# A change to a kernel

A Trainium2 kernel in Tile. Each change is traced through the code before it is run; then its result is given, and at the end why.

## The inputs

The reference program's inputs, by name, type and shape:

~~~text
x: float32 [64, 32, 512]
cond_128: float32 [64, 128]
fside_S_0: float32 [32]
L0_cond_W0: float32 [128, 128]
L0_cond_b0: float32 [128]
L0_cond_W1: float32 [128, 128]
L0_cond_b1: float32 [128]
L0_cond_W2: float32 [128, 8]
L0_cond_b2: float32 [8]
L0_cond_weight: float32 [8, 32, 32, 1]
L0_cond_bias_k: float32 [8, 32]
L0_attn_in_proj_w: float32 [10304, 512]
L0_attn_conv_weight: float32 [6144, 4]
L0_attn_conv_bias: float32 [6144]
L0_attn_dt_bias: float32 [64]
L0_attn_A_log: float32 [64]
L0_attn_D: float32 [64]
L0_attn_norm_weight: float32 [4096]
L0_attn_out_proj_w: float32 [512, 4096]
L0_cond2_weight: float32 [32, 8, 9]
L0_cond2_c_weight: float32 [32, 128]
L0_ffn_weight: float32 [512, 512]
L0_ffn_bias: float32 [512]
L0_ffn_centroids: float32 [64, 512]
L0_ffn_assignments: int32 [512]
~~~

## The kernel

This version passes the check below.

~~~python
from contextlib import ExitStack
import concourse.bass as bass
import concourse.tile as tile
from concourse import mybir
from concourse._compat import with_exitstack
F32 = mybir.dt.float32
F32R = mybir.dt.float32r
BF16 = mybir.dt.bfloat16
AF = mybir.ActivationFunctionType
ALU = mybir.AluOpType
AX = mybir.AxisListType
PSUM = bass.MemoryType.PSUM
DRAM = bass.MemoryType.DRAM
P = 128
NB = 64
L = 32
DM = 512
NG = 8
HPG = 8
NT = 4
TOK = 512
NBG = 4
KC = 4
EPS = 1e-05
THRESHOLD = 0.01
INV_TEMPERATURE = 10.0
@with_exitstack
def mamba_block_kernel(
    ctx: ExitStack,
    tc: tile.TileContext,
    x_in, pack1, pack2, wk, win, wdt, wout, tw, wf, bf, cent, asg, cl_in, out,
):
    nc = tc.nc
    const = ctx.enter_context(tc.tile_pool(name="const", bufs=1))
    dram = ctx.enter_context(tc.tile_pool(name="dram", bufs=1, space=DRAM))
    x1_d = [dram.tile([16, L, DM], F32, tag=f"x1_{t}", name=f"x1_{t}") for t in range(NT)]
    wsp_d = [
        dram.tile([P, 2, KC, P], F32, tag=f"wsp_{n}", name=f"wsp_{n}") for n in range(10 * NG)
    ]
    wos_d = [dram.tile([P, 2, KC, DM], F32, tag=f"wos_{g}", name=f"wos_{g}") for g in range(NG)]
    da_d = [dram.tile([P, 256], F32, tag=f"da_{t}", name=f"da_{t}") for t in range(NT)]
    PACK1 = (("condT", NB), ("w0", P), ("w1", P), ("w2", 8), ("b2", 8), ("b0", 1), ("b1", 1))
    PACK2 = (
        ("ident", P), ("cw", P), ("convw", 192), ("convb", 48), ("dsk", 32), ("nw", 32),
        ("same", L), ("pick", 8), ("bk", L), ("dtb", 1), ("alog", 1), ("fs", 1),
    )
    def packed(ap, fields, name, eng):
        n = sum(f[1] for f in fields)
        t = const.tile([P, n], F32, tag=name, name=name)
        eng.dma_start(out=t, in_=ap)
        r, at = {}, 0
        for k, m in fields:
            r[k] = t[:, at : at + m]
            at += m
        return r
    k1 = packed(pack1, PACK1, "pack1", nc.sync)
    ones = const.tile([P, P], F32, tag="ones", name="ones")
    nc.vector.memset(ones, 1.0)
    warm = const.tile([P, 1], F32, tag="warm", name="warm")
    nc.scalar.activation(warm, ones[:, 0:1], AF.Gelu)
    mhalf = const.tile([P, NBG], F32, tag="mhalf", name="mhalf")
    nc.vector.memset(mhalf, -0.5)
    main = ExitStack()
    sb = main.enter_context(tc.tile_pool(name="sb", bufs=1))
    ps = main.enter_context(tc.tile_pool(name="ps", bufs=1, space=PSUM))
    def bank(name, rows=P, cols=TOK):
        return ps.tile([rows, cols], F32, tag="mm", name=name, bufs=7)
    abd = const.tile([P, NBG, P], F32, tag="abd", name="abd")
    nc.vector.memset(abd, 0.0)
    bbd = const.tile([P, NBG, P], F32, tag="bbd", name="bbd")
    nc.vector.memset(bbd, 0.0)
    wk_s = const.tile([P, L, 8], F32, tag="wk_s", name="wk_s")
    nc.sync.dma_start(out=wk_s, in_=wk)
    acc_of = {}
    def load_acc(T):
        acc = sb.tile([P, NBG, DM], F32, tag="acc", name=f"acc{T}", bufs=2)
        nc.sync.dma_start(
            out=acc,
            in_=x_in[16 * T : 16 * T + 16].rearrange("(g b) s d -> (b s) g d", g=NBG),
        )
        acc_of[T] = acc
    load_acc(0)
    k2 = packed(pack2, PACK2, "pack2", nc.sync)
    ident, same, bk_s = k2["ident"], k2["same"], k2["bk"]
    convw_s = k2["convw"].rearrange("p (c k) -> p c k", k=4)
    convb_s, nw_s = k2["convb"], k2["nw"]
    xw = const.tile([P, NG, 4, 4], F32, tag="xw", name="xw")
    xb = const.tile([P, NG, 4], F32, tag="xb", name="xb")
    xd = const.tile([P, NG, 2], F32, tag="xd", name="xd")
    skip = const.tile([P, NG, 2, L], F32, tag="skip", name="skip")
    dta = const.tile([P, 2], F32, tag="dta", name="dta")
    wdt_s = sb.tile([P, KC, P], F32, tag="raw", name="wdt_s", bufs=4)
    nc.sync.dma_start(out=wdt_s, in_=wdt)
    h1_ps = ps.tile([P, NB], F32, tag="gs", name="h1_ps", bufs=1)
    nc.tensor.matmul(h1_ps, lhsT=k1["w0"], rhs=k1["condT"], start=True, stop=True)
    h1 = const.tile([P, NB], F32, tag="h1", name="h1")
    nc.scalar.activation(h1, h1_ps, AF.Gelu, bias=k1["b0"])
    h2_ps = ps.tile([P, NB], F32, tag="gs", name="h2_ps", bufs=1)
    nc.tensor.matmul(h2_ps, lhsT=k1["w1"], rhs=h1, start=True, stop=True)
    h2 = const.tile([P, NB], F32, tag="h2", name="h2")
    nc.scalar.activation(h2, h2_ps, AF.Gelu, bias=k1["b1"])
    agg_of = {}
    def attend(T):
        h2r = sb.tile([P, 16, L], F32, tag="y", name=f"h2r{T}", bufs=3)
        nc.vector.tensor_copy(
            h2r, h2[:, 16 * T : 16 * T + 16].unsqueeze(2).to_broadcast([P, 16, L])
        )
        lg_ps = bank(f"lg_ps{T}", P, 32).rearrange("p (g k) -> p g k", g=NBG)
        for bg in range(NBG):
            nc.tensor.matmul(
                lg_ps[:, bg, :],
                lhsT=h2r[:, 4 * bg : 4 * bg + 4, :].rearrange("p b i -> p (b i)"),
                rhs=k1["w2"],
                start=True,
                stop=True,
            )
        full = [P, NBG, 8]
        lg = sb.tile(full, F32, tag="lg", name=f"lg{T}", bufs=1)
        nc.vector.tensor_tensor(lg, lg_ps, k1["b2"].unsqueeze(1).to_broadcast(full), ALU.add)
        mx = sb.tile([P, NBG], F32, tag="mx", name=f"mx{T}", bufs=2)
        nc.vector.tensor_reduce(mx, lg, AX.X, ALU.max)
        nc.vector.tensor_tensor(lg, lg, mx.unsqueeze(2).to_broadcast(full), ALU.subtract)
        att = sb.tile(full, F32, tag="att", name=f"att{T}", bufs=1)
        nc.scalar.activation(att, lg, AF.Exp)
        sm = sb.tile([P, NBG], F32, tag="sm", name=f"sm{T}", bufs=2)
        nc.vector.tensor_reduce(sm, att, AX.X, ALU.add)
        nc.vector.reciprocal(sm, sm)
        nc.vector.tensor_tensor(att, att, sm.unsqueeze(2).to_broadcast(full), ALU.mult)
        agg = sb.tile([P, NBG, L], F32, tag="agg", name=f"agg{T}", bufs=1)
        nc.vector.tensor_tensor(lg, att, k2["pick"].unsqueeze(1).to_broadcast(full), ALU.mult)
        asel = sb.tile([P, NBG], F32, tag="asel", name=f"asel{T}", bufs=1)
        nc.vector.tensor_reduce(asel, lg, AX.X, ALU.add)
        tmps = {}
        for bg in (3, 0, 1, 2):
            tmp = sb.tile([P, L, 8], F32, tag="aggt", name=f"aggt{T}_{bg}", bufs=2)
            (nc.gpsimd if bg == 3 else nc.vector).tensor_tensor(
                tmp, wk_s, att[:, bg, :].unsqueeze(1).to_broadcast([P, L, 8]), ALU.mult
            )
            tmps[bg] = tmp
            if bg < 3:
                nc.vector.tensor_reduce(agg[:, bg, :], tmp, AX.X, ALU.add)
        agg_of[T] = nc.vector.tensor_reduce(agg[:, 3, :], tmps[3], AX.X, ALU.add).ins
        for q in range(4):
            r = slice(32 * q, 32 * q + 32)
            nc.scalar.copy(abd[r, :, r], agg[r])
            nc.gpsimd.tensor_tensor(
                bbd[r, :, r],
                asel[r].unsqueeze(2).to_broadcast([32, NBG, L]),
                bk_s[r, :].unsqueeze(1).to_broadcast([32, NBG, L]),
                ALU.mult,
            )
    def mm_split(o, a_hi, a_lo, b_hi, b_lo, n):
        last = 3 * n - 1
        j = 0
        for a, b in ((a_hi, b_hi), (a_lo, b_hi), (a_hi, b_lo)):
            for k in range(n):
                nc.tensor.matmul(o, lhsT=a(k), rhs=b(k), start=j == 0, stop=j == last)
                j += 1
    hid_of, cast_of = {}, {}
    def cond(T):
        acc = acc_of[T]
        hid = sb.tile([P, 2, KC, TOK], F32R, tag="hid", name=f"hid{T}", bufs=2)
        hid_hi, hid_lo = hid[:, 0], hid[:, 1]
        hid_of[T] = (hid_hi, hid_lo)
        for k in range(KC):
            h_ps = bank(f"h_ps{T}_{k}")
            for bg in range(NBG):
                nc.tensor.matmul(
                    h_ps[:, 128 * bg : 128 * bg + 128],
                    lhsT=acc[:, bg, 128 * k : 128 * k + 128],
                    rhs=abd[:, bg, :],
                    start=True,
                    stop=True,
                )
            if k == 0:
                b_ps = bank(f"b_ps{T}")
                nc.tensor.matmul(
                    b_ps, lhsT=ones, rhs=bbd.rearrange("p g t -> p (g t)"), start=True, stop=True
                )
                cb_t = sb.tile([P, TOK], F32, tag="y", name=f"cb{T}", bufs=3)
                nc.scalar.copy(cb_t, b_ps)
            h_sb = sb.tile([P, TOK], F32, tag="y", name=f"h_sb{T}_{k}", bufs=3)
            nc.vector.tensor_tensor(h_sb, h_ps, cb_t, ALU.add)
            cast_of[T] = nc.scalar.copy(hid_hi[:, k, :], h_sb).ins
            nc.vector.tensor_tensor(
                hid_lo[:, k, :], h_sb, hid_hi[:, k, :].bitcast(F32), ALU.subtract
            )
            yield
    ctxT = const.tile([P, NB], F32, tag="ctxT", name="ctxT")
    wdt_hi = const.tile([P, 2, KC, P], F32R, tag="wdt_hi", name="wdt_hi")
    wdt_lo = const.tile([P, 2, KC, P], F32R, tag="wdt_lo", name="wdt_lo")
    e1 = const.tile([P, 1], F32, tag="e1", name="e1")
    e2 = const.tile([P, 1], F32, tag="e2", name="e2")
    def setup_x():
        cwx = k2["convw"][:, 0:128].rearrange("p (g q k) -> p q g k", q=4, k=4)
        cbx = convb_s[:, 0:32].rearrange("p (g q) -> p q g", q=4)
        cdx = k2["dsk"].rearrange("p (g q) -> p q g", q=4)
        for q in range(4):
            r = slice(32 * q, 32 * q + 32)
            for c in range(4):
                a = slice(32 * c, 32 * c + 32)
                nc.gpsimd.tensor_copy(xw[r, :, c, :], cwx[a, q])
                nc.gpsimd.tensor_copy(xb[r, :, c], cbx[a, q])
            for f in range(2):
                nc.gpsimd.tensor_copy(xd[r, :, f], cdx[64 * f : 64 * f + 32, q])
        for f in range(2):
            nc.gpsimd.tensor_tensor(
                skip[:, :, f, :],
                xd[:, :, f].unsqueeze(2).to_broadcast([P, NG, L]),
                same.unsqueeze(1).to_broadcast([P, NG, L]),
                ALU.mult,
            )
    def setup_rest():
        at = sum(w for _, w in PACK2[:-3])
        for q in range(4):
            for hh in range(2):
                for f in range(2):
                    r = 32 * q + 16 * hh + 8 * f
                    nc.sync.dma_start(
                        out=dta[r : r + 8], in_=pack2[2 * q + f : 64 : 8, at : at + 2]
                    )
        wz = sb.tile([P, 2, KC, P], F32, tag="dt", name="wz", bufs=1)
        nc.vector.memset(wz, 0.0)
        wv = wdt_s[:, :, 0:64].rearrange("p k (g q f) -> p f k q g", q=4, f=2)
        for hh in range(2):
            dst = wz[:, hh].rearrange("p k (q h f g) -> p h f k q g", q=4, h=2, f=2)
            for f in range(2):
                nc.vector.tensor_copy(dst[:, hh, f], wv[:, f])
        nc.scalar.copy(wdt_hi, wz)
        nc.vector.tensor_tensor(wdt_lo, wz, wdt_hi.bitcast(F32), ALU.subtract)
        ac = const.tile([P, 2], F32, tag="ac", name="ac")
        nc.vector.tensor_scalar(ac[:, 0:1], dta[:, 1:2], 88.0, None, ALU.min)
        nc.vector.tensor_scalar(ac[:, 1:2], dta[:, 1:2], 88.0, 0.0, ALU.subtract, ALU.max)
        nc.vector.tensor_scalar(ac[:, 1:2], ac[:, 1:2], 80.0, None, ALU.min)
        nc.scalar.activation(e1, ac[:, 0:1], AF.Exp)
        nc.scalar.activation(e2, ac[:, 1:2], AF.Exp)
        ct_ps = ps.tile([P, NB], F32, tag="gs", name="ct_ps", bufs=1)
        nc.tensor.matmul(ct_ps, lhsT=k2["cw"], rhs=k1["condT"], start=True, stop=True)
        nc.vector.tensor_scalar(ctxT, ct_ps, k2["fs"], None, ALU.add)
    dtt_of, m_of = {}, {}
    def dt_mm(T):
        hid_hi, hid_lo = hid_of[T]
        d_ps = bank(f"d_ps{T}")[:, 0:256]
        n = 0
        for a, b in ((wdt_hi, hid_hi), (wdt_lo, hid_hi), (wdt_hi, hid_lo)):
            for hh in range(2):
                for k in range(KC):
                    nc.tensor.matmul(
                        d_ps, lhsT=a[:, hh, k, :], rhs=b[:, k, 256 * hh : 256 * hh + 256],
                        start=n == 0, stop=n == 23,
                    )
                    n += 1
        return d_ps
    def dt_stage(T):
        d_ps = dt_mm(T)
        w = sb.tile([P, 5, 256], F32, tag="dt", name=f"dt{T}", bufs=1)
        v, e, s, q, m = (w[:, n] for n in range(5))
        nc.vector.tensor_scalar(v, d_ps, dta[:, 0:1], None, ALU.add)
        nc.scalar.activation(e, v, AF.Abs)
        nc.scalar.activation(e, e, AF.Exp, scale=-1.0)
        yield
        nc.vector.tensor_scalar(s, e, 2.0, None, ALU.add)
        nc.vector.reciprocal(s, s)
        nc.vector.tensor_tensor(s, s, e, ALU.mult)
        nc.vector.tensor_tensor(e, s, s, ALU.mult)
        yield
        nc.vector.tensor_scalar(q, e, 1.0 / 15.0, None, ALU.mult)
        for c in (13.0, 11.0, 9.0, 7.0, 5.0, 3.0):
            nc.vector.scalar_tensor_tensor(q, q, 1.0 / c, e, ALU.add, ALU.mult)
            if c in (11.0, 5.0):
                yield
        nc.vector.scalar_tensor_tensor(q, q, 1.0, s, ALU.add, ALU.mult)
        nc.vector.tensor_scalar(v, v, 0.0, None, ALU.max)
        yield
        nc.vector.scalar_tensor_tensor(v, q, 2.0, v, ALU.mult, ALU.add)
        nc.vector.tensor_scalar(m, v, e1, 1.0e4, ALU.mult, ALU.min)
        nc.vector.tensor_scalar(m, m, e2, 200.0, ALU.mult, ALU.min)
        nc.scalar.activation(m, m, AF.Exp, scale=-1.0)
        nc.vector.memset(m.rearrange("h (b t) -> h b t", t=L)[:, :, 0:1], 0.0)
        m_of[T] = m
        dtt = sb.tile([P, 8, L], F32, tag="dtt", name=f"dtt{T}", bufs=2)
        nc.vector.transpose(dtt.rearrange("p b j -> p (b j)"), v)
        dtt_of[T] = dtt.rearrange("p b (h g) -> p h b g", h=4)
        yield
    def da_store(T):
        nc.sync.dma_start(out=da_d[T], in_=m_of.pop(T))
    ORDER = [("B", 0), ("C", 0), ("x", 0), ("z", 0), ("x", 1), ("z", 1),
             ("x", 2), ("z", 2), ("x", 3), ("z", 3)]
    def chunk_id(g, kind, c):
        if kind == "z":
            return 4 * g + c
        if kind == "x":
            return 32 + 4 * g + c
        return (64 if kind == "B" else 72) + g
    raws = {}
    splits = {}
    def w_tile(n):
        return sb.tile([P, 2, KC, P], F32R, tag="wsp", name=f"wsp{n}", bufs=7)
    def w_load(n):
        i, c = divmod(n, 10)
        if i >= NT * NG:
            return
        if i >= NG:
            w = w_tile(n)
            nc.sync.dma_start(out=w.bitcast(F32), in_=wsp_d[n % (10 * NG)])
            splits[n] = w
            return
        w = sb.tile([P, KC, P], F32, tag="raw", name=f"w{n}", bufs=4)
        kind, k = ORDER[c]
        if kind == "x":
            for q in range(4):
                nc.sync.dma_start(
                    out=w[:, :, 32 * q : 32 * q + 32],
                    in_=win[32 + 4 * i + q][:, :, 32 * k : 32 * k + 32],
                )
        else:
            nc.sync.dma_start(out=w, in_=win[chunk_id(i, kind, k)])
        raws[n] = w
    ahead = [0]
    def w_ahead(n):
        while ahead[0] <= n + (5 if ahead[0] < 10 * NG else 6):
            w_load(ahead[0])
            ahead[0] += 1
    def w_split(n):
        if n >= NG * 10:
            return
        w = raws.pop(n)
        t = w_tile(n)
        nc.scalar.copy(t[:, 0], w)
        nc.gpsimd.tensor_tensor(t[:, 1], w, t[:, 0].bitcast(F32), ALU.subtract)
        splits[n] = t
    keep = []
    state = {}
    def chunk(i, c):
        n = 10 * i + c
        g = i % NG
        kind, k = ORDER[c]
        st = state[i]
        w_ahead(n)
        with tc.issue_after(cast_of[0]):
            w_split(n + 3)
        for m, t in keep:
            nc.sync.dma_start(out=wsp_d[m], in_=t.bitcast(F32))
        keep.clear()
        w2 = splits.pop(n)
        if i < NG:
            keep.append((n, w2))
        hi, lo = w2[:, 0], w2[:, 1]
        hid_hi, hid_lo = hid_of[i // NG]
        o = bank(f"mm{n}")
        mm_split(
            o,
            lambda q: hi[:, q, :],
            lambda q: lo[:, q, :],
            lambda q: hid_hi[:, q, :],
            lambda q: hid_lo[:, q, :],
            KC,
        )
        tag, bufs = {"B": ("B", 2), "C": ("C", 2), "x": ("x", 4), "z": ("z", 6)}[kind]
        t = sb.tile([P, TOK], F32, tag=tag, name=f"{kind}{n}", bufs=bufs)
        if kind == "z":
            nc.scalar.activation(t, o, AF.Silu)
        else:
            if kind == "x":
                taps, bias = xw[:, g, k, :], xb[:, g, k : k + 1]
            else:
                cc = chunk_id(g, kind, k) - 32
                taps, bias = convw_s[:, cc, :], convb_s[:, cc : cc + 1]
            nc.scalar.activation(t, o, AF.Identity, bias=bias, scale=taps[:, 3:4])
            ov = o.rearrange("p (b t) -> p b t", t=L)
            tv = t.rearrange("p (b t) -> p b t", t=L)
            for d in (1, 2, 3):
                nc.vector.scalar_tensor_tensor(
                    tv[:, :, d:],
                    ov[:, :, : L - d],
                    taps[:, 3 - d : 4 - d],
                    tv[:, :, d:],
                    ALU.mult,
                    ALU.add,
                )
            nc.scalar.activation(t, t, AF.Silu)
        st[(kind, k)] = t
    def flip(i, k):
        st = state[i]
        t = st.pop(("x", k))
        if k == 0:
            st["xs"] = sb.tile([P, 16, 4, L], F32, tag="xs", name=f"xs{i}", bufs=1)
        nc.vector.transpose(st["xs"][:, :, k], t.rearrange("p (n t) -> p n t", t=L))
    def da_load(i):
        T, g = divmod(i, NG)
        da = sb.tile([P, 4, 256], F32, tag="da", name=f"da{i}", bufs=1)
        for q in range(4):
            src = da_d[T][32 * q : 32 * q + 32].rearrange("(h g) x -> g h x", g=NG)[g]
            nc.sync.dma_start(
                out=da[32 * q : 32 * q + 32], in_=src.partition_broadcast(32)
            )
        state[i]["da"] = da
    def scan(i):
        T, g = divmod(i, NG)
        st = state[i]
        src = sb.tile([P, 4, 8, L], F32, tag="src", name=f"src{i}", bufs=1)
        nc.gpsimd.tensor_tensor(
            src,
            dtt_of[T][:, :, :, g].unsqueeze(3).to_broadcast([P, 4, 8, L]),
            same.unsqueeze(1).unsqueeze(1).to_broadcast([P, 4, 8, L]),
            ALU.mult,
        )
        flat = src.rearrange("p h b t -> p (h b t)")
        nc.vector.tensor_tensor_scan(
            flat, st.pop("da").rearrange("p h x -> p (h x)"), flat, 0.0, ALU.mult, ALU.add
        )
        st["dec"] = src
    def gram(i, hh):
        st = state[i]
        if hh == 0:
            st["g_ps"] = ps.tile([P, 16, L], F32, tag="gs", name=f"g_ps{i}", bufs=1)
        b, c = st[("B", 0)], st[("C", 0)]
        for n in range(8 * hh, 8 * hh + 8):
            at = slice(32 * n, 32 * n + 32)
            for q in range(4):
                nc.tensor.matmul(
                    st["g_ps"][32 * q : 32 * q + 32, n, :],
                    lhsT=b[:, at], rhs=c[:, at], start=True, stop=True,
                )
    def decay(i):
        st = state[i]
        dec = st["dec"].rearrange("p (h f) b t -> p h f (b t)", h=2)
        gv = st.pop("g_ps").rearrange("p (h b) t -> p h (b t)", h=2)
        nc.vector.tensor_tensor(
            dec, dec, gv.unsqueeze(2).to_broadcast([P, 2, 2, 256]), ALU.mult
        )
        for f in range(2):
            d = st["dec"].rearrange("p (h f) b t -> p f h b t", h=2)[:, f]
            nc.vector.tensor_tensor(
                d,
                d,
                skip[:, i % NG, f].unsqueeze(1).unsqueeze(1).to_broadcast([P, 2, 8, L]),
                ALU.add,
            )
    def y_part(i, a, e):
        st = state[i]
        if a == 0:
            st["y"] = [bank(f"y{i}_{q}") for q in range(4)]
        for n in range(a, e):
            hh, b = divmod(n, 8)
            for f in range(2):
                for q in range(4):
                    r = slice(32 * q, 32 * q + 32)
                    nc.tensor.matmul(
                        st["y"][q][64 * f : 64 * f + 64, 32 * n : 32 * n + 32],
                        lhsT=st["xs"][r, n, 2 * f : 2 * f + 2].rearrange("p e x -> p (e x)"),
                        rhs=st["dec"][r, 2 * hh + f, b, :],
                        start=True,
                        stop=True,
                    )
    def yend(i, c):
        g = i % NG
        st = state[i]
        cc = 4 * g + c
        y = st["y"][c]
        y2 = sb.tile([P, TOK], F32, tag="y2", name=f"y2{i}_{c}", bufs=3)
        nc.scalar.activation(y2, y, AF.Square)
        z = st.pop(("z", c))
        nc.vector.scalar_tensor_tensor(
            z, y, nw_s[:, cc : cc + 1], z, ALU.mult, ALU.mult
        )
        if c == 0:
            st["y2"] = y2
            st["yhi"] = sb.tile([P, 4, TOK], F32R, tag="yhi", name=f"yhi{i}", bufs=1)
            st["ylo"] = sb.tile([P, 4, TOK], F32R, tag="ylo", name=f"ylo{i}", bufs=1)
        else:
            nc.gpsimd.tensor_tensor(y2, st["y2"], y2, ALU.add)
            st["y2"] = y2
        hi, lo = st["yhi"][:, c, :], st["ylo"][:, c, :]
        nc.scalar.copy(hi, z)
        nc.vector.tensor_tensor(lo, z, hi.bitcast(F32), ALU.subtract)
    def sumsq(i):
        st = state[i]
        ys = st.pop("y2")
        yt = sb.tile([P, 16, L], F32, tag="y2", name=f"yt{i}", bufs=3)
        nc.vector.transpose(yt.rearrange("p b c -> p (b c)"), ys)
        part = sb.tile([P, 16], F32, tag="part", name=f"part{i}", bufs=2)
        nc.vector.tensor_reduce(part, yt, AX.X, ALU.add)
        st["part"] = part
    def sumsq2(i):
        st = state[i]
        part = st.pop("part")
        s_ps = bank(f"s_ps{i}", P, NBG)
        pv = part.rearrange("p (g b) -> p b g", b=4)
        for q in range(4):
            nc.tensor.matmul(
                s_ps[32 * q : 32 * q + 32, :], lhsT=same, rhs=pv[:, q, :], start=True, stop=True
            )
        var = sb.tile([P, NBG], F32, tag="var", name=f"var{i}", bufs=2)
        nc.vector.tensor_scalar(var, s_ps, 1.0 / 512.0, EPS, ALU.mult, ALU.add)
        r = sb.tile([P, NBG], F32, tag="r", name=f"r{i}", bufs=2)
        nc.gpsimd.tensor_tensor(r, var, mhalf, ALU.pow)
        st["r"] = r
    wo_of, wo_new = {}, []
    def wo_load(i):
        T, g = divmod(i, NG)
        t = sb.tile([P, 2, 4, DM], F32R, tag="wo", name=f"wo{i}", bufs=1)
        wo_of[i] = (t[:, 0], t[:, 1])
        if T:
            for h in range(2):
                nc.sync.dma_start(out=t[:, h].bitcast(F32), in_=wos_d[g][:, h])
            return
        for k in range(4):
            w = sb.tile([P, DM], F32, tag="raw", name=f"wor{i}_{k}", bufs=4)
            nc.sync.dma_start(out=w, in_=wout[g, :, k, :])
            nc.scalar.copy(t[:, 0, k, :], w)
            nc.gpsimd.tensor_tensor(t[:, 1, k, :], w, t[:, 0, k, :].bitcast(F32), ALU.subtract)
        wo_new.append((g, t))
    def wo_store():
        for g, t in wo_new:
            nc.sync.dma_start(out=wos_d[g], in_=t.bitcast(F32))
        wo_new.clear()
    def outp(i, bg):
        T, g = divmod(i, NG)
        st = state[i]
        hi, lo = wo_of[i]
        c = slice(128 * bg, 128 * bg + 128)
        o = bank(f"o{i}_{bg}")
        mm_split(
            o,
            lambda k: st["yhi"][:, k, c],
            lambda k: st["ylo"][:, k, c],
            lambda k: hi[:, k, :],
            lambda k: lo[:, k, :],
            4,
        )
        st[("o", bg)] = o
    def outp_end(i, bg):
        T, g = divmod(i, NG)
        st = state[i]
        o = st.pop(("o", bg))
        acc = acc_of[T]
        nc.vector.scalar_tensor_tensor(
            acc[:, bg, :], o, st["r"][:, bg : bg + 1], acc[:, bg, :], ALU.mult, ALU.add
        )
        if g == NG - 1:
            nc.gpsimd.dma_start(
                out=x1_d[T][4 * bg : 4 * bg + 4].rearrange("b s d -> (b s) d"),
                in_=acc[:, bg, :],
            )
    w_ahead(-2)
    attend(0)
    w_ahead(-1)
    p_of, c2_of, ffn = {}, {}, {}
    hits = {}
    def p_load(j):
        pr = sb.tile([P, 4, 130], F32, tag="raw", name=f"pr{j}", bufs=4)
        T, jj = divmod(j, 4)
        nc.vector.memset(pr[:, :, 0:1], 0.0)
        nc.vector.memset(pr[:, :, 129:130], 0.0)
        for f in range(4):
            nc.sync.dma_start(
                out=pr[32 * f : 32 * f + 32, :, 1:129],
                in_=x1_d[T][4 * jj : 4 * jj + 4, :, 128 * f : 128 * f + 128].rearrange(
                    "b s m -> s b m"
                ),
            )
        p_of[j] = pr
    def split_load(src, shape, name, tg, bufs):
        raw = sb.tile(shape, F32, tag="raw", name=name + "r", bufs=4)
        nc.sync.dma_start(out=raw, in_=src)
        hi = sb.tile(shape, F32R, tag=tg, name=name + "h", bufs=bufs)
        lo = sb.tile(shape, F32R, tag=tg, name=name + "l", bufs=bufs)
        nc.scalar.copy(hi, raw)
        nc.gpsimd.tensor_tensor(lo, raw, hi.bitcast(F32), ALU.subtract)
        ffn[name] = (hi, lo)
    def ffn_start():
        split_load(tw, [P, 3, P], "tw", "x", 4)
        for j in range(3):
            p_load(j)
        p_split(0)
        p_split(1)
        ffn["qsel"] = const.tile([P, 16], F32, tag="qsel", name="qsel")
        ffn["ones"] = const.tile([P, P], BF16, tag="ones_b", name="ones_b")
        nc.vector.memset(ffn["ones"], 1.0)
    def p_split(j):
        pr = p_of.pop(j)
        t = sb.tile([P, 2, 4, 130], F32R, tag="wsp", name=f"ps{j}", bufs=7)
        hi, lo = t[:, 0], t[:, 1]
        nc.scalar.copy(hi, pr)
        nc.gpsimd.tensor_tensor(lo, pr, hi.bitcast(F32), ALU.subtract)
        ffn[("p", j)] = (hi, lo)
    def c2_tiles(T):
        if T < 2:
            t = sb.tile([P, 2, 4, TOK], F32R, tag="hid", name=f"c2_{T}", bufs=2)
            return t[:, 0], t[:, 1]
        tags = (("xs", 1), ("acc", 2)) if T == 2 else (("yhi", 1), ("ylo", 1))
        return tuple(
            sb.tile([P, 4, TOK], F32R, tag=tg, name=f"c2_{T}_{tg}", bufs=nb) for tg, nb in tags
        )
    def conv(j):
        if j + 3 < 16:
            p_load(j + 3)
        if j + 2 < 16:
            p_split(j + 2)
        tw_hi, tw_lo = ffn["tw"]
        hi, lo = ffn.pop(("p", j))
        o = bank(f"cv{j}").rearrange("p (b m) -> p b m", b=4)
        mm_split(
            o,
            lambda k: tw_hi[:, k, :],
            lambda k: tw_lo[:, k, :],
            lambda k: hi[:, :, k : k + 128],
            lambda k: lo[:, :, k : k + 128],
            3,
        )
        c2 = sb.tile([P, 4, P], F32, tag="BC"[j % 2], name=f"c2s{j}", bufs=2)
        nc.vector.tensor_tensor(
            c2, o, ctxT[:, 4 * j : 4 * j + 4].unsqueeze(2).to_broadcast([P, 4, P]), ALU.add
        )
        ffn[("c2", j)] = c2
    def c2_xpose(j):
        T, jj = divmod(j, 4)
        c2 = ffn.pop(("c2", j))
        if jj == 0:
            c2_of[T] = c2_tiles(T)
        o = bank(f"ctp{j}").rearrange("p (b f o) -> p b f o", b=4, f=4)
        for b in range(4):
            nc.tensor.transpose(o[:, b].rearrange("p f o -> p (f o)"), c2[:, b, :], ident)
        src = o.rearrange("p b f o -> p f b o")
        cols = slice(128 * jj, 128 * jj + 128)
        hi, lo = (t[:, :, cols].rearrange("p f (b o) -> p f b o", o=L) for t in c2_of[T])
        nc.scalar.copy(hi, src)
        nc.vector.tensor_tensor(lo, src, hi.bitcast(F32), ALU.subtract)
    def route(T):
        ct_hi, ct_lo = ffn["ct"]
        c2_hi, c2_lo = c2_of[T]
        o = bank(f"lo{T}", 64)
        mm_split(
            o,
            lambda k: ct_hi[:, k, :],
            lambda k: ct_lo[:, k, :],
            lambda k: c2_hi[:, k, :],
            lambda k: c2_lo[:, k, :],
            4,
        )
        ls = sb.tile([64, TOK], F32, tag="y2", name=f"ls{T}", bufs=3)
        nc.scalar.copy(ls, o)
        ffn[("ls", T)] = ls
    def route2(T):
        ls = ffn.pop(("ls", T))
        t_ps = ps.tile([P, NBG, 64], F32, tag="gs", name=f"lt{T}", bufs=1)
        for bg in range(NBG):
            nc.tensor.transpose(
                t_ps[:, bg, :], ls[:, 128 * bg : 128 * bg + 128], ident[:64, :64]
            )
        full = [P, NBG, 64]
        mx = sb.tile([P, NBG], F32, tag="mx", name=f"rmx{T}", bufs=2)
        nc.vector.tensor_reduce(mx, t_ps, AX.X, ALU.max)
        d = sb.tile(full, F32, tag="aggt", name=f"d{T}", bufs=2)
        nc.vector.tensor_tensor(d, t_ps, mx.unsqueeze(2).to_broadcast(full), ALU.subtract)
        nc.scalar.activation(d, d, AF.Exp, scale=INV_TEMPERATURE)
        sm = sb.tile([P, NBG], F32, tag="sm", name=f"rsm{T}", bufs=2)
        nc.vector.tensor_reduce(sm, d, AX.X, ALU.add)
        nc.vector.reciprocal(sm, sm)
        nc.vector.tensor_tensor(d, d, sm.unsqueeze(2).to_broadcast(full), ALU.mult)
        hit = sb.tile(full, BF16, tag="hit", name=f"hit{T}", bufs=4)
        nc.vector.tensor_scalar(hit, d, THRESHOLD, None, ALU.is_gt)
        nc.vector.tensor_reduce(ffn["qsel"][:, 4 * T : 4 * T + 4], hit, AX.X, ALU.max)
        hits[T] = hit
    units = [lambda j=j: conv(j) for j in range(4)]
    for j in range(16):
        units.append(lambda j=j: c2_xpose(j))
        if j < 12:
            units.append(lambda j=j: conv(j + 4))
        if j % 4 == 0 and j:
            units.append(lambda j=j: route(j // 4 - 1))
        if j % 4 == 1 and j > 1:
            units.append(lambda j=j: route2(j // 4 - 1))
    def unit(n=1):
        for _ in range(n):
            units.pop(0)()
    NI = NT * NG
    def out_step(i, bg):
        outp(i, bg)
        if bg == 0:
            sumsq2(i)
        outp_end(i, bg)
        if bg == 3:
            state.pop(i)
            wo_of.pop(i)
    order = ExitStack()
    order.enter_context(
        tc.manual_schedule(engines={mybir.EngineType.PE, mybir.EngineType.SP})
    )
    w_split(0)
    with tc.issue_after(agg_of[0]):
        setup_rest()
    for _ in cond(0):
        pass
    dt_steps = dt_stage(0)
    next(dt_steps)
    with tc.issue_after(cast_of[0]):
        w_split(1)
        w_split(2)
    setup_x()
    cond_steps = iter(())
    for i in range(NI):
        j = i - 1
        T, g = divmod(i, NG)
        state[i] = {}
        chunk(i, 0)
        if i and g == 0:
            da_store(T)
        chunk(i, 1)
        if i == 0:
            for _ in dt_steps:
                pass
        if j >= 0:
            y_part(j, 6, 11)
        chunk(i, 2)
        chunk(i, 3)
        if i:
            da_load(i)
        if j >= 0:
            y_part(j, 11, 16)
            yend(j, 0)
        chunk(i, 4)
        flip(i, 0)
        gram(i, 0)
        wo_store()
        if j >= 0:
            yend(j, 1)
        if g == 6 and T + 1 < NT:
            cond_steps = cond(T + 1)
        if g == 7 and T + 1 < NT:
            dt_steps = dt_stage(T + 1)
        chunk(i, 5)
        if i == 0:
            da_store(0)
            da_load(0)
        scan(i)
        if j >= 0:
            yend(j, 2)
        next(cond_steps, None)
        next(dt_steps, None)
        if g == 5 and T + 1 < NT:
            attend(T + 1)
            load_acc(T + 1)
        chunk(i, 6)
        flip(i, 1)
        gram(i, 1)
        if j >= 0:
            yend(j, 3)
            sumsq(j)
        decay(i)
        next(dt_steps, None)
        chunk(i, 7)
        if j >= 0:
            out_step(j, 0)
        next(cond_steps, None)
        next(dt_steps, None)
        chunk(i, 8)
        flip(i, 2)
        if j >= 0:
            out_step(j, 1)
        next(cond_steps, None)
        next(dt_steps, None)
        if i == NI - 1:
            ffn_start()
        chunk(i, 9)
        flip(i, 3)
        next(dt_steps, None)
        if j >= 0:
            out_step(j, 2)
            out_step(j, 3)
        next(cond_steps, None)
        next(dt_steps, None)
        y_part(i, 0, 6)
        wo_load(i)
    j = NI - 1
    unit(1)
    y_part(j, 6, 11)
    unit(1)
    y_part(j, 11, 16)
    for c in range(4):
        yend(j, c)
    sumsq(j)
    unit(2)
    split_load(cent, [P, 4, 64], "ct", "z", 6)
    unit(4)
    for bg in range(4):
        out_step(j, bg)
    wf_t = sb.tile([P, 2, 4, DM], F32R, tag="wo", name="wf_t", bufs=1)
    wf_hi, wf_lo = wf_t[:, 0], wf_t[:, 1]
    for k in range(4):
        unit(2)
        wr = sb.tile([P, DM], F32, tag="raw", name=f"wfr{k}", bufs=4)
        nc.sync.dma_start(out=wr, in_=wf[:, k, :])
        nc.scalar.copy(wf_hi[:, k, :], wr)
        nc.gpsimd.tensor_tensor(wf_lo[:, k, :], wr, wf_hi[:, k, :].bitcast(F32), ALU.subtract)
    asg_i = sb.tile([64, DM], mybir.dt.int32, tag="y2", name="asg_i", bufs=3)
    nc.sync.dma_start(out=asg_i, in_=asg.partition_broadcast(64))
    cl = const.tile([64, 2], F32, tag="cl", name="cl")
    nc.sync.dma_start(out=cl, in_=cl_in)
    asg_f = sb.tile([64, DM], F32, tag="y2", name="asg_f", bufs=3)
    nc.vector.tensor_copy(asg_f, asg_i)
    br = sb.tile([P, 2, DM], F32, tag="da", name="br", bufs=1)
    bias_b, rsel = br[:, 0], br[:, 1]
    nc.sync.dma_start(out=bias_b, in_=bf.partition_broadcast(P))
    unit(len(units))
    oh = sb.tile([64, DM], BF16, tag="B", name="oh", bufs=2)
    nc.vector.tensor_scalar(oh, asg_f, cl[:, 0:1], None, ALU.is_equal)
    oh2 = sb.tile([64, DM], BF16, tag="B", name="oh2", bufs=2)
    nc.vector.tensor_scalar(oh2, asg_f, cl[:, 1:2], None, ALU.is_equal)
    nc.vector.tensor_tensor(oh, oh, oh2, ALU.max)
    fo, x1t = {}, {}
    def x1_load(j):
        T, jj = divmod(j, 4)
        tg, nb = (("raw", 4), ("x", 4))[j % 2]
        x1 = sb.tile([P, DM], F32, tag=tg, name=f"x1s{j}", bufs=nb)
        nc.sync.dma_start(
            out=x1, in_=x1_d[T][4 * jj : 4 * jj + 4].rearrange("b s d -> (b s) d")
        )
        x1t[j] = x1
    def dense(j, lo=0, hi=DM):
        T, jj = divmod(j, 4)
        cols = slice(128 * jj, 128 * jj + 128)
        c2_hi, c2_lo = c2_of[T]
        o = bank(f"fo{j}_{lo}")[:, : hi - lo]
        mm_split(
            o,
            lambda k: c2_hi[:, k, cols],
            lambda k: c2_lo[:, k, cols],
            lambda k: wf_hi[:, k, lo:hi],
            lambda k: wf_lo[:, k, lo:hi],
            4,
        )
        fo[(j, lo)] = o
    for j in range(6):
        x1_load(j)
    dense(0)
    route(3)
    dense(1)
    route2(3)
    dense(2)
    cnt_ps = ps.tile([64, 2], F32, tag="gs", name="cnt_ps", bufs=1)
    for n in range(16):
        nc.tensor.matmul(
            cnt_ps, lhsT=hits[n // 4][:, n % 4, :], rhs=ffn["ones"][:, 0:2],
            start=n == 0, stop=n == 15,
        )
    csel = const.tile([64, 1], F32, tag="csel", name="csel")
    nc.vector.tensor_scalar(csel, cnt_ps[:, 0:1], 0.5, None, ALU.is_gt)
    crep = const.tile([64, P], BF16, tag="crep", name="crep")
    nc.vector.tensor_scalar(crep, ffn["ones"][:64, :], csel, None, ALU.mult)
    dense(3)
    r_ps = ps.tile([P, DM], F32, tag="gs", name="r_ps", bufs=1)
    nc.tensor.matmul(r_ps, lhsT=crep, rhs=oh, start=True, stop=True)
    nc.scalar.copy(rsel, r_ps)
    bm = sb.tile([P, DM], F32, tag="dt", name="bm", bufs=1)
    nc.vector.tensor_tensor(bm, bias_b, rsel, ALU.mult)
    def finish(j, lo=0, hi=DM):
        q = ffn["qsel"][:, j : j + 1]
        o = fo.pop((j, lo))
        x1 = x1t[j]
        nc.vector.scalar_tensor_tensor(
            x1[:, lo:hi], bm[:, lo:hi], q, x1[:, lo:hi], ALU.mult, ALU.add
        )
        d = sb.tile([P, hi - lo], F32, tag="y", name=f"fd{j}_{lo}", bufs=3)
        nc.vector.scalar_tensor_tensor(d, o, q, rsel[:, lo:hi], ALU.mult, ALU.mult)
        nc.vector.tensor_tensor(d, d, x1[:, lo:hi], ALU.add)
        nc.sync.dma_start(
            out=out[4 * j : 4 * j + 4].rearrange("b s d -> (b s) d")[:, lo:hi], in_=d
        )
    for j in range(4, 16):
        if j + 2 < 16:
            x1_load(j + 2)
        finish(j - 4)
        if j < 15:
            dense(j)
    dense(15, 0, 256)
    for j in range(12, 15):
        finish(j)
    dense(15, 256, 512)
    finish(15, 0, 256)
    finish(15, 256, 512)
    order.close()
    main.close()
_INS = ["x_in", "pack1", "pack2", "wk", "win", "wdt", "wout", "tw", "wf", "bf", "cent", "asg", "cl_in"]
def _layout(inputs):
    import numpy as np
    g = {k: np.asarray(v) for k, v in inputs.items()}
    def dperm(a, axis):
        a = np.moveaxis(a, axis, -1)
        s = a.shape
        a = a.reshape(s[:-1] + (128, 4)).swapaxes(-1, -2).reshape(s)
        return np.moveaxis(a, -1, axis)
    def col(v):
        return v.reshape(-1, 1)
    r = {}
    r["x_in"] = dperm(g["x"], 2)
    r["wk"] = np.tile(g["L0_cond_weight"][..., 0].transpose(2, 1, 0), (4, 1, 1))
    bk = np.zeros((32, 32), np.float32)
    bk[:8] = g["L0_cond_bias_k"]
    g1 = [
        g["cond_128"].T, g["L0_cond_W0"], g["L0_cond_W1"], g["L0_cond_W2"],
        np.tile(g["L0_cond_b2"], (128, 1)), col(g["L0_cond_b0"]), col(g["L0_cond_b1"]),
    ]
    r["pack1"] = np.concatenate(g1, axis=1)
    g2 = [
        np.eye(128, dtype=np.float32),
        np.tile(g["L0_cond2_c_weight"].T, (1, 4)),
        g["L0_attn_conv_weight"].reshape(48, 128, 4).transpose(1, 0, 2).reshape(128, 192),
        g["L0_attn_conv_bias"].reshape(48, 128).T,
        np.repeat(g["L0_attn_D"], 64).reshape(32, 128).T,
        g["L0_attn_norm_weight"].reshape(32, 128).T,
        np.tile(np.eye(32, dtype=np.float32), (4, 1)),
        np.tile(np.eye(32, 8, dtype=np.float32), (4, 1)),
        np.tile(bk, (4, 1)),
        col(np.tile(g["L0_attn_dt_bias"], 2)),
        col(np.tile(g["L0_attn_A_log"], 2)),
        col(np.tile(g["fside_S_0"], 4)),
    ]
    r["pack2"] = np.concatenate(g2, axis=1)
    w = dperm(g["L0_attn_in_proj_w"], 1)
    r["win"] = w[:10240].reshape(80, 128, 4, 128).transpose(0, 3, 2, 1)
    r["wdt"] = np.tile(w[10240:].reshape(64, 4, 128).transpose(2, 1, 0), (1, 1, 2))
    r["wout"] = dperm(g["L0_attn_out_proj_w"], 0).T.reshape(8, 4, 128, 512).transpose(0, 2, 1, 3)
    cw9 = g["L0_cond2_weight"]
    tw = np.zeros((4, 32, 3, 4, 32), np.float32)
    for f in range(4):
        for d in range(3):
            for f2 in range(4):
                k = 4 + 4 * (d - 1) + f - f2
                if 0 <= k < 9:
                    for q in range(4):
                        s = slice(8 * q, 8 * q + 8)
                        tw[f, s, d, f2, s] = cw9[s, :, k].T
    r["tw"] = tw.reshape(128, 3, 128)
    wf = dperm(dperm(g["L0_ffn_weight"], 0), 1)
    r["wf"] = wf.T.reshape(4, 128, 512).transpose(1, 0, 2)
    r["bf"] = dperm(g["L0_ffn_bias"], 0)
    r["cent"] = dperm(g["L0_ffn_centroids"], 1).T.reshape(4, 128, 64).transpose(1, 0, 2)
    r["asg"] = dperm(g["L0_ffn_assignments"], 0)
    c = np.arange(64, dtype=np.float32)
    r["cl_in"] = np.stack([c, np.arange(-64, 0).astype(np.float32)], axis=1)
    return {k: np.ascontiguousarray(v) for k, v in r.items()}
def kernel(**inputs):
    import numpy as _np
    import concourse.bacc as _bacc
    import concourse.tile as _tile
    from concourse import mybir as _mybir
    from concourse.bass_utils import run_bass_kernel_spmd as _run
    nc = _bacc.Bacc("TRN2", target_bir_lowering=False, num_devices=1)
    arrays, args = {}, []
    laid = _layout(inputs)
    for name in _INS:
        a = laid[name]
        arrays[f"in_{name}_dram"] = a
        args.append(
            nc.dram_tensor(f"in_{name}_dram", a.shape, _mybir.dt.from_np(a.dtype), kind="ExternalInput").ap()
        )
    args.append(
        nc.dram_tensor("out_0_dram", (64, 32, 512), _mybir.dt.from_np(_np.dtype("float32")), kind="ExternalOutput").ap()
    )
    with _tile.TileContext(nc) as tc:
        mamba_block_kernel(tc, *args)
    r = _run(nc, [arrays], core_ids=[0])
    o = r.results[0]["out_0_dram"].reshape(64, 32, 4, 128)
    return _np.ascontiguousarray(o.transpose(0, 1, 3, 2)).reshape(64, 32, 512)
~~~

## The check

Each version is built for the chip and then run in the instruction-level simulator with its race detector on. The run must end, and the outputs must be finite and agree with the reference within bounds. A version can fail by a data race, a semaphore race, a deadlock, NaN or inf, wrong values, a read of memory that it has not written, or a refusal by the build. The simulator fills memory that was never written with NaN and refuses most reads of bytes that still belong to an earlier tile. Tile gives a tile its slot at its first write; tiles of one tag take their slots in the order in which the code first writes them, while other ready work may be reordered; a deadlock over slots is found when the kernel is built.

## Change 1, to the kernel above

~~~diff
--- before.py
+++ after.py
@@ -34,6 +34,7 @@
     const = ctx.enter_context(tc.tile_pool(name="const", bufs=1))
     dram = ctx.enter_context(tc.tile_pool(name="dram", bufs=1, space=DRAM))
     x1_d = [dram.tile([16, L, DM], F32, tag=f"x1_{t}", name=f"x1_{t}") for t in range(NT)]
+    x1p_d = [dram.tile([4, P, 4, P], F32, tag=f"x1p_{t}", name=f"x1p_{t}") for t in range(NT)]
     wsp_d = [
         dram.tile([P, 2, KC, P], F32, tag=f"wsp_{n}", name=f"wsp_{n}") for n in range(10 * NG)
     ]
@@ -543,24 +544,57 @@
                 out=x1_d[T][4 * bg : 4 * bg + 4].rearrange("b s d -> (b s) d"),
                 in_=acc[:, bg, :],
             )
+            rows = x1p_d[T][bg].rearrange("(s f) b m -> b s f m", f=4)
+            for b in range(4):
+                (nc.sync if T == NT - 1 else nc.gpsimd).dma_start(
+                    out=rows[b],
+                    in_=acc[32 * b : 32 * b + 32, bg, :].rearrange("s (f m) -> s f m", f=4),
+                )
     w_ahead(-2)
     attend(0)
     w_ahead(-1)
     p_of, c2_of, ffn = {}, {}, {}
     hits = {}
     def p_load(j):
-        pr = sb.tile([P, 4, 130], F32, tag="raw", name=f"pr{j}", bufs=4)
+        pr = sb.tile([P, 4, 130], F32, tag="wsp", name=f"pr{j}", bufs=7)
         T, jj = divmod(j, 4)
         nc.vector.memset(pr[:, :, 0:1], 0.0)
         nc.vector.memset(pr[:, :, 129:130], 0.0)
-        for f in range(4):
+        nc.sync.dma_start(out=pr[:, :, 1:129], in_=x1p_d[T][jj])
+        p_of[j] = pr
+    tww = const.tile([P, 3, 32], F32, tag="tww", name="tww")
+    ctxr = const.tile([P, 16, 4], F32, tag="ctxr", name="ctxr")
+    def turned_setup():
+        twr = sb.tile([P, 3, P], F32, tag="raw", name="twr", bufs=4)
+        rows = tw.rearrange("(f s) d n -> s f (d n)", f=4)
+        for k in range(32):
             nc.sync.dma_start(
-                out=pr[32 * f : 32 * f + 32, :, 1:129],
-                in_=x1_d[T][4 * jj : 4 * jj + 4, :, 128 * f : 128 * f + 128].rearrange(
-                    "b s m -> s b m"
-                ),
-            )
-        p_of[j] = pr
+                out=twr[4 * k : 4 * k + 4].rearrange("f d n -> f (d n)"), in_=rows[k]
+            )
+        for q in range(4):
+            r = slice(32 * q, 32 * q + 32)
+            nc.gpsimd.tensor_copy(
+                tww[r].rearrange("p d (f c) -> p d f c", f=4),
+                twr[r].rearrange("p d (f o) -> p d f o", f=4)[:, :, :, 8 * q : 8 * q + 8],
+            )
+        back = sb.tile([P, 4, P], F32, tag="y", name="back", bufs=3)
+        turn = sb.tile([P, 4, P], F32, tag="y", name="turn", bufs=3)
+        by_o = ident.rearrange("p (f q c) -> p q f c", f=4, q=4)
+        by_q = ident.rearrange("p (q f c) -> p q f c", f=4, q=4)
+        for r in range(4):
+            bo = back[:, r].rearrange("p (f q c) -> p q f c", f=4, q=4)
+            bq = turn[:, r].rearrange("p (q f c) -> p q f c", f=4, q=4)
+            for q in range(4):
+                nc.gpsimd.tensor_copy(bo[:, q], by_q[:, (q + r) % 4])
+                nc.gpsimd.tensor_copy(bq[:, (q + r) % 4], by_o[:, q])
+        ffn["back"] = back
+        ct = ctxT.rearrange("p (t r b) -> p r t b", r=4, b=4)
+        cr = ctxr.rearrange("p (t r) b -> p r t b", r=4)
+        o = bank("turn_ps")[:, 0:NB].rearrange("p (r t b) -> p r t b", r=4, b=4)
+        for r in range(4):
+            nc.tensor.matmul(o[:, r], lhsT=turn[:, r], rhs=ct[:, r], start=True, stop=True)
+        for r in range(4):
+            nc.vector.tensor_copy(cr[:, r], o[:, r])
     def split_load(src, shape, name, tg, bufs):
         raw = sb.tile(shape, F32, tag="raw", name=name + "r", bufs=4)
         nc.sync.dma_start(out=raw, in_=src)
@@ -570,21 +604,11 @@
         nc.gpsimd.tensor_tensor(lo, raw, hi.bitcast(F32), ALU.subtract)
         ffn[name] = (hi, lo)
     def ffn_start():
-        split_load(tw, [P, 3, P], "tw", "x", 4)
-        for j in range(3):
-            p_load(j)
-        p_split(0)
-        p_split(1)
+        ffn["next"] = 0
+        p_more(5)
         ffn["qsel"] = const.tile([P, 16], F32, tag="qsel", name="qsel")
         ffn["ones"] = const.tile([P, P], BF16, tag="ones_b", name="ones_b")
         nc.vector.memset(ffn["ones"], 1.0)
-    def p_split(j):
-        pr = p_of.pop(j)
-        t = sb.tile([P, 2, 4, 130], F32R, tag="wsp", name=f"ps{j}", bufs=7)
-        hi, lo = t[:, 0], t[:, 1]
-        nc.scalar.copy(hi, pr)
-        nc.gpsimd.tensor_tensor(lo, pr, hi.bitcast(F32), ALU.subtract)
-        ffn[("p", j)] = (hi, lo)
     def c2_tiles(T):
         if T < 2:
             t = sb.tile([P, 2, 4, TOK], F32R, tag="hid", name=f"c2_{T}", bufs=2)
@@ -593,27 +617,38 @@
         return tuple(
             sb.tile([P, 4, TOK], F32R, tag=tg, name=f"c2_{T}_{tg}", bufs=nb) for tg, nb in tags
         )
-    def conv(j):
-        if j + 3 < 16:
-            p_load(j + 3)
-        if j + 2 < 16:
-            p_split(j + 2)
-        tw_hi, tw_lo = ffn["tw"]
-        hi, lo = ffn.pop(("p", j))
-        o = bank(f"cv{j}").rearrange("p (b m) -> p b m", b=4)
-        mm_split(
-            o,
-            lambda k: tw_hi[:, k, :],
-            lambda k: tw_lo[:, k, :],
-            lambda k: hi[:, :, k : k + 128],
-            lambda k: lo[:, :, k : k + 128],
-            3,
-        )
-        c2 = sb.tile([P, 4, P], F32, tag="BC"[j % 2], name=f"c2s{j}", bufs=2)
-        nc.vector.tensor_tensor(
-            c2, o, ctxT[:, 4 * j : 4 * j + 4].unsqueeze(2).to_broadcast([P, 4, P]), ALU.add
-        )
-        ffn[("c2", j)] = c2
+    def p_more(n):
+        for _ in range(n):
+            j = ffn["next"]
+            if j < 12:
+                p_load(j)
+                ffn["next"] = j + 1
+    def conv(js):
+        src = [p_of.pop(j) for j in js]
+        o = [bank(f"cv{j}") for j in js]
+        for d in range(3):
+            for j, s, t in zip(js, src, o):
+                for q in range(4):
+                    at = 32 * ((q + j) % 4)
+                    rows = slice(32 * q, 32 * q + 32)
+                    nc.tensor.matmul(
+                        t[at : at + 32].rearrange("p (b m) -> p b m", b=4),
+                        lhsT=tww[rows, d, :],
+                        rhs=s[rows, :, d : d + 128],
+                        start=d == 0,
+                        stop=d == 2,
+                    )
+        for j, t in zip(js, o):
+            tg, nb = (("B", 2), ("C", 2), ("x", 4))[2 if j // 4 % 2 else j % 2]
+            c2 = sb.tile([P, 4, P], F32, tag=tg, name=f"c2s{j}", bufs=nb)
+            nc.vector.tensor_tensor(
+                c2,
+                t.rearrange("p (b m) -> p b m", b=4),
+                ctxr[:, j].unsqueeze(2).to_broadcast([P, 4, P]),
+                ALU.add,
+            )
+            ffn[("c2", j)] = c2
+        p_more(len(js))
     def c2_xpose(j):
         T, jj = divmod(j, 4)
         c2 = ffn.pop(("c2", j))
@@ -621,7 +656,11 @@
             c2_of[T] = c2_tiles(T)
         o = bank(f"ctp{j}").rearrange("p (b f o) -> p b f o", b=4, f=4)
         for b in range(4):
-            nc.tensor.transpose(o[:, b].rearrange("p f o -> p (f o)"), c2[:, b, :], ident)
+            nc.tensor.transpose(
+                o[:, b].rearrange("p f o -> p (f o)"),
+                c2[:, b, :],
+                ffn["back"][:, j % 4, :],
+            )
         src = o.rearrange("p b f o -> p f b o")
         cols = slice(128 * jj, 128 * jj + 128)
         hi, lo = (t[:, :, cols].rearrange("p f (b o) -> p f b o", o=L) for t in c2_of[T])
@@ -663,15 +702,16 @@
         nc.vector.tensor_scalar(hit, d, THRESHOLD, None, ALU.is_gt)
         nc.vector.tensor_reduce(ffn["qsel"][:, 4 * T : 4 * T + 4], hit, AX.X, ALU.max)
         hits[T] = hit
-    units = [lambda j=j: conv(j) for j in range(4)]
-    for j in range(16):
-        units.append(lambda j=j: c2_xpose(j))
-        if j < 12:
-            units.append(lambda j=j: conv(j + 4))
-        if j % 4 == 0 and j:
-            units.append(lambda j=j: route(j // 4 - 1))
-        if j % 4 == 1 and j > 1:
-            units.append(lambda j=j: route2(j // 4 - 1))
+    def at(f, *a):
+        return lambda: f(*a)
+    units = [at(conv, (0, 1)), at(conv, (2, 3)), at(conv, (4, 5, 6, 7))]
+    units += [at(c2_xpose, j) for j in range(4)]
+    units += [at(conv, (8, 9, 10, 11)), at(route, 0)]
+    units += [at(c2_xpose, j) for j in range(4, 8)]
+    units += [at(route2, 0), at(route, 1)]
+    units += [at(c2_xpose, j) for j in range(8, 12)]
+    units += [at(route2, 1), at(route, 2), at(conv, (12, 13, 14, 15)), at(route2, 2)]
+    units += [at(c2_xpose, j) for j in range(12, 16)]
     def unit(n=1):
         for _ in range(n):
             units.pop(0)()
@@ -761,6 +801,8 @@
             out_step(j, 1)
         next(cond_steps, None)
         next(dt_steps, None)
+        if i == NI - 3:
+            turned_setup()
         if i == NI - 1:
             ffn_start()
         chunk(i, 9)
@@ -781,9 +823,9 @@
     for c in range(4):
         yend(j, c)
     sumsq(j)
+    unit(5)
+    split_load(cent, [P, 4, 64], "ct", "z", 6)
     unit(2)
-    split_load(cent, [P, 4, 64], "ct", "z", 6)
-    unit(4)
     for bg in range(4):
         out_step(j, bg)
     wf_t = sb.tile([P, 2, 4, DM], F32R, tag="wo", name="wf_t", bufs=1)
@@ -794,6 +836,8 @@
         nc.sync.dma_start(out=wr, in_=wf[:, k, :])
         nc.scalar.copy(wf_hi[:, k, :], wr)
         nc.gpsimd.tensor_tensor(wf_lo[:, k, :], wr, wf_hi[:, k, :].bitcast(F32), ALU.subtract)
+    for j in range(12, 16):
+        p_load(j)
     asg_i = sb.tile([64, DM], mybir.dt.int32, tag="y2", name="asg_i", bufs=3)
     nc.sync.dma_start(out=asg_i, in_=asg.partition_broadcast(64))
     cl = const.tile([64, 2], F32, tag="cl", name="cl")
~~~

### Trace

1. Hunks in order.
- `x1p_d`: four DRAM tiles [4, P, 4, P].
- `outp_end`: four extra DMAs per `bg` into `x1p_d`, on gpsimd for T<3 and on sync for T=3.
- `p_load`: tag `raw` becomes `wsp`, with one DMA from `x1p_d`.
- `tww`, `ctxr` and `turned_setup`: tags `raw` and `y`, one `mm` bank.
- `ffn_start` and `p_split`: splitting is dropped and `p_more(5)` comes in.
- `conv`: 32x32 fp32 matmuls for groups of 2 or 4 j; `c2` goes to tags B, C or x.
- `c2_xpose`: the identity becomes `back[:, j % 4]`.
- Units are reordered; `turned_setup` runs at i=29; `unit(5)`, `unit(2)`; `p_load(12..15)` follows the wf loop.

2. Does the DRAM layout agree with the reader? `"(s f) b m -> b s f m"` places x[b, s, 128f+m] at row 4s+f. The four b times 32 s times 4 f fill all 128 rows and all four b of `x1p_d[T][bg]`. `p_load` reads [P, 4, 128] whole into columns 1:129, and the memsets fill columns 0 and 129. All 130 columns are written, and Tile orders the store before the load through the shared DRAM tile.

3. Weights. `rows[k]` is [4, 384] and lands on partitions 4k..4k+3, so `twr` partition 4s+f holds `tw[32f+s]`; k=0..31 fills 128 partitions. Quadrant q holds s=8q..8q+7. `_layout` makes `tw` nonzero only where input and output channels share the same 8-block. The copy takes `8 * q : 8 * q + 8` for each f, giving 32 columns f*8+c. Nothing nonzero is lost, and `tww` is fully written. The GpSimd copies stay in the same partitions in SBUF.

4. Output position. For j=1, q=3: `at` = 32*((3+1)%4) = 0, so partition 8f+c holds original row 32f+24+c. `back[:, 1]` column 32f+8q+c takes `ident` column 32*((q+1)%4)+8f+c; for q=3 that is column 8f+c. Multiplying `c2.T` by it puts the value in column 32f+24+c, the old order. For r=0, q=2: partition 64+8f+c goes to 32f+16+c. The Trainium skill, "TensorE: Matmul & The Clock Gate", gives the transpose as `in.T @ identity`, so a permutation in that operand permutes columns. It does not expressly speak of non-identity operands in transpose mode, which leaves some residue.

5. Context. `turn[:, r]` column 32((q+r)%4)+8f+c takes `ident` column 32f+8q+c, so the product moves `ctxT` row 32f+8q+c to the rotated position. `ct` splits column 16t+4r+b, and `ctxr` index 4t+r equals j. For j=5: t=1, r=1, `ctxT` columns 20..23, as before. The four matmuls in `turn_ps` each start and stop on their own 16 columns. A later start clears bits and not data, so finished columns survive.

6. Do the interleaved `conv` groups damage each other? `start=d == 0` opens four groups in one bank, at quadrants (q+j)%4. "PSUM — Partial Sum Buffer" in the Trainium skill makes the zero region bank x written quadrant and calls groups in different quadrants independent. For j=0, d=0 the starts hit quadrants 0, 1, 2 and 3; d=1 and d=2 add in the same ones. No start recurs in a quadrant.

7. Do different row tiles collide? In bank cv0, row tile q writes only quadrant q; in cv1 only (q+1)%4. Each bank x quadrant has one row tile for all three d. The same page measured the collision for one bank x quadrant, though it also quotes a stricter sentence from the vendor for a whole bank. Each bank's earlier user is released through a ScalarE or VectorE read, so old row tiles are not in flight. By the measured rule this closes; the strict wording remains the main doubt.

8. `wsp` slots, seven. At `ffn_start` weights 313..319 hold them; 313..317 have been multiplied, so pr0..4 fit. After `conv((0,1))`, pr5 and pr6 take 318 and 319. After (2,3), pr7 and pr8 take pr0 and pr1. After (4..7), pr9..11 take pr2..4, and the next call stops at 12. pr4 is read in (4..7), earlier in PE order. `conv((4,5,6,7))` needs pr7, whose slot waits only on `conv((0,1))`. pr12..15 take pr5..8, whose last reader is (8..11), unit index 7. No SP wait looks forward.

9. Units: 1+1+5 pop indices 0..6; then `ct` is loaded; `unit(2)` pops conv (8..11) and `route(0)`. `ct` exists. Four `out_step` calls follow, and the wf loop pops eight, through index 16 (`c2_xpose(9)`). conv (12..15) is index 21, after `p_load(12..15)`, so `p_of` holds all four. The T=3 stores on SP precede those loads and wait for `outp_end`, whose inputs need no later SP DMA.

10. `c2s` tiles: 0..3 use B/C, 4..7 use x, 8..11 use B/C after transposes 0..3, 12..15 use x after 4..7. `oh` and `oh2` take B after transposes 8 and 10. `y2`: ls0, ls1, asg_i, asg_f, ls2; ls0 is released by `route2(0)` and ls1 by `route2(1)`, each before the slot is needed. `y`: `back` and `turn` come at i=29, after the last `cond`; the `fd` tiles come after `c2_xpose(15)`.

11. Banks: y31 holds four, cv0..cv2 make seven, and cv3 waits for the add that frees cv0; that add writes a free B slot. (4..7) needs four after the `yend` calls, (12..15) four of seven. No cycle.

12. `c2_tiles`: c2_0 and c2_1 take `hid` after chunk 319. c2_2 takes `xs` after `y_part(31)` and the old acc2 slot. c2_3 takes `yhi`/`ylo` after `out_step(31, 3)`.

13. Space in bytes: before, const about 21868 and sb about 189008, total 210876 of about 212,800. Added: `tww` 384 and `ctxr` 256. Saved: `wsp` 7*(4160-4096)=448 and `raw` 4*32=128. Net +64, about 210940 before small padding, so it fits.

14. Operands: fp32 at K=32, M=32, N=512 fills one bank exactly; starts are multiples of 32. The local `at` in `conv` does not touch the outer `at` function. Direct fp32 replaces split operands, so precision does not fall.

15. Weighing: no fault is found. The riskiest access is the four row tiles writing one bank, closed by `at = 32 * ((q + j) % 4)`, one row tile per quadrant. The permuted transpose comes second. The forecast is a pass.

Verdict before the run: it passes the check (chance of passing: 82 in 100).

### Result

The version passed the check.

## Why change 1 passed

A near version produced NaN or inf:

~~~text
NonfiniteError: x1p_3_67 has 65536 nan elements, 100%
~~~

From that version to this one:

~~~diff
--- before.py
+++ after.py
@@ -547,5 +547,5 @@
             rows = x1p_d[T][bg].rearrange("(s f) b m -> b s f m", f=4)
             for b in range(4):
-                nc.gpsimd.dma_start(
+                (nc.sync if T == NT - 1 else nc.gpsimd).dma_start(
                     out=rows[b],
                     in_=acc[32 * b : 32 * b + 32, bg, :].rearrange("s (f m) -> s f m", f=4),
@@ -621,7 +621,7 @@
         for _ in range(n):
             j = ffn["next"]
-            if j < 16:
+            if j < 12:
                 p_load(j)
-            ffn["next"] = j + 1
+                ffn["next"] = j + 1
     def conv(js):
         src = [p_of.pop(j) for j in js]
@@ -703,13 +703,14 @@
         nc.vector.tensor_reduce(ffn["qsel"][:, 4 * T : 4 * T + 4], hit, AX.X, ALU.max)
         hits[T] = hit
-    units = [lambda: conv((0, 1)), lambda: conv((2, 3)), lambda: conv((4, 5, 6, 7))]
-    for j in range(16):
-        units.append(lambda j=j: c2_xpose(j))
-        if j in (3, 7):
-            units.append(lambda j=j: conv(tuple(range(j + 5, j + 9))))
-        if j % 4 == 0 and j:
-            units.append(lambda j=j: route(j // 4 - 1))
-        if j % 4 == 1 and j > 1:
-            units.append(lambda j=j: route2(j // 4 - 1))
+    def at(f, *a):
+        return lambda: f(*a)
+    units = [at(conv, (0, 1)), at(conv, (2, 3)), at(conv, (4, 5, 6, 7))]
+    units += [at(c2_xpose, j) for j in range(4)]
+    units += [at(conv, (8, 9, 10, 11)), at(route, 0)]
+    units += [at(c2_xpose, j) for j in range(4, 8)]
+    units += [at(route2, 0), at(route, 1)]
+    units += [at(c2_xpose, j) for j in range(8, 12)]
+    units += [at(route2, 1), at(route, 2), at(conv, (12, 13, 14, 15)), at(route2, 2)]
+    units += [at(c2_xpose, j) for j in range(12, 16)]
     def unit(n=1):
         for _ in range(n):
@@ -823,7 +824,7 @@
         yend(j, c)
     sumsq(j)
+    unit(5)
+    split_load(cent, [P, 4, 64], "ct", "z", 6)
     unit(2)
-    split_load(cent, [P, 4, 64], "ct", "z", 6)
-    unit(4)
     for bg in range(4):
         out_step(j, bg)
@@ -836,4 +837,6 @@
         nc.scalar.copy(wf_hi[:, k, :], wr)
         nc.gpsimd.tensor_tensor(wf_lo[:, k, :], wr, wf_hi[:, k, :].bitcast(F32), ALU.subtract)
+    for j in range(12, 16):
+        p_load(j)
     asg_i = sb.tile([64, DM], mybir.dt.int32, tag="y2", name="asg_i", bufs=3)
     nc.sync.dma_start(out=asg_i, in_=asg.partition_broadcast(64))
~~~

The most fragile point is when the T=3 loads are traced. `x1p_d[3]` is written only in `outp_end(31, bg)`, inside the four `out_step(j, bg)` calls after `sumsq(j)`. `p_load(12)` to `p_load(15)` read it. The line `if j < 12:` in `p_more` holds those loads back, and `for j in range(12, 16): p_load(j)` comes after the `out_step` and wf loops. `conv((12, 13, 14, 15))` is unit index 21, popped later still.

The near version had `if j < 16:`. `ffn_start` loaded 0 to 4, `conv((0, 1))` 5 and 6, `conv((2, 3))` 7 and 8, and `conv((4, 5, 6, 7))`, index 2, loaded 9 to 12. `conv((8, 9, 10, 11))`, index 7, was popped by `unit(4)` and reached 13 to 15. All four loads were traced before any T=3 store, so no read-after-write edge existed.

The message fits: 65536 = 128 × 4 × 128 is exactly one `x1p_d[3][jj]` slice, all NaN. It does not name the load; the first is likely j=12. The rule comes from the code's order: the store must be traced before the load that needs it.

The units hunk is needed too. In the old list `conv` of 12 to 15 was index 14, inside the wf loop's pops and so before the deferred loads.

The trace in hindsight. Steps 8 and 9 decided it: `p_more` "stops at 12", and "The T=3 stores on SP precede those loads". Recounted: pops 0 to 6, then 7 and 8, then 9 to 16; `conv` of 12 to 15 at 21. Space: 21868 + 189008 = 210876, and +640 −576 gives 210940. 

Step 15 ranked the four row tiles per bank as riskiest; the near version failed at the load order instead. Step 4's doubt about a permutation in `nc.tensor.transpose` is settled for the simulator only. Step 7's doubt, the vendor's whole-bank wording against the measured bank × quadrant rule, stays open for the chip: not run.

To carry over. When a prefetch through a DRAM tile is moved into a shared helper, count which call first reaches the last group and check that every store to that slice is traced earlier. Count the consumer's position in the work list against the deferred loads as well.
